# A change to a kernel

A Trainium2 kernel in Tile for eight cores. Each change is traced through the code before it is run; then its result is given, and at the end why.

## The inputs

From the reference program:

~~~python
kernel_name = 'mk_recurrent_d1_jaxref_r4_ee35cf'
_drawn_inputs = setup_float32
def setup_float32(seed: int=0):
    np.random.seed(seed)
    _w = jnp.asarray
    def _L0_attn_setup():
        import jax, jax.numpy as jnp
        import numpy as np
        N_HEADS = 16
        ROPE_BASE = 10000.0
        def _rope(x):
            B, L, H, Dh = x.shape
            half = Dh // 2
            inv_freq = 1.0 / ROPE_BASE ** (jnp.arange(0, half, dtype=jnp.float32) / half)
            ang = jnp.arange(L, dtype=jnp.float32)[:, None] * inv_freq[None, :]
            cos = jnp.concatenate([jnp.cos(ang), jnp.cos(ang)], axis=-1).astype(x.dtype)
            sin = jnp.concatenate([jnp.sin(ang), jnp.sin(ang)], axis=-1).astype(x.dtype)
            cos = cos[None, :, None, :]
            sin = sin[None, :, None, :]
            x1, x2 = (x[..., :half], x[..., half:])
            rot = jnp.concatenate([-x2, x1], axis=-1)
            return x * cos + rot * sin
        key = jax.random.key(0)
        k1, k2, k3 = jax.random.split(key, 3)
        B, L, D = (2, 512, 256)
        x = jax.random.normal(k1, (B, L, D), dtype=jnp.float32)
        w_qkv = jax.random.normal(k2, (3 * D, D), dtype=jnp.float32) * D ** (-0.5)
        w_out = jax.random.normal(k3, (D, D), dtype=jnp.float32) * D ** (-0.5)
        return {'x': x, 'w_qkv': w_qkv, 'w_out': w_out}
    _L0_attn_in = _L0_attn_setup()
    def _L0_ffn_setup():
        import jax, jax.numpy as jnp
        import numpy as np
        B, S, H, E, D = (4, 1024, 256, 8, 64)
        key = jax.random.key(0)
        k0, k1, k2, k3, k4 = jax.random.split(key, 5)
        scale_h = 1.0 / np.sqrt(H)
        scale_d = 1.0 / np.sqrt(D)
        return {'x': jax.random.normal(k0, (B, S, H), dtype=jnp.float32), 'gate_w': jax.random.normal(k1, (E, H), dtype=jnp.float32) * scale_h, 'wg': jax.random.normal(k2, (E, H, D), dtype=jnp.float32) * scale_h, 'wu': jax.random.normal(k3, (E, H, D), dtype=jnp.float32) * scale_h, 'wd': jax.random.normal(k4, (E, D, H), dtype=jnp.float32) * scale_d}
    _L0_ffn_in = _L0_ffn_setup()
    _d = {'L0_attn_x': _L0_attn_in['x'], 'L0_attn_w_qkv': _L0_attn_in['w_qkv'], 'L0_attn_w_out': _L0_attn_in['w_out'], 'L0_ffn_gate_w': _L0_ffn_in['gate_w'], 'L0_ffn_wg': _L0_ffn_in['wg'], 'L0_ffn_wu': _L0_ffn_in['wu'], 'L0_ffn_wd': _L0_ffn_in['wd']}
    _x0 = _d['L0_attn_x']
    _d['L0_attn_x'] = jax.random.normal(jax.random.fold_in(jax.random.key(0), 1), (2, 2048, 256), dtype=_x0.dtype)
    del _x0
    return _d
def setup_float32(seed=0):
    import zlib
    import numpy as np
    out = dict(_drawn_inputs(seed))
    spreads = {}
    factors = {}
    for name, (base, spread) in spreads.items():
        noise = np.random.default_rng([zlib.crc32(name.encode()), seed]).standard_normal(out[name].shape)
        drawn = base * np.exp(spread * noise) if base else spread * noise
        out[name] = jnp.asarray(drawn.astype(out[name].dtype))
    for name, factor in factors.items():
        out[name] = (out[name] * factor).astype(out[name].dtype)
    return out
def setup_inputs():
    return {k: jnp.asarray(v).astype(jnp.bfloat16) for k, v in setup_float32(0).items()}
~~~

## The kernel

This version passes the check below.

~~~python
import numpy as np
import ml_dtypes
import concourse.bass as bass
import concourse.tile as tile
from concourse import mybir
F32 = mybir.dt.float32
BF16 = mybir.dt.bfloat16
ALU = mybir.AluOpType
AF = mybir.ActivationFunctionType
AX = mybir.AxisListType
B, L, D = 2, 2048, 256
H, DH = 16, 16
E, FD = 8, 64
EPS = 1e-5
NCH = 4
RING = 3
RSUM_MIN, RSUM_MAX = 1e-36, 1e25
RUNS = [(0, 0, 512), (1, 0, 512), (2, 0, 256), (3, 0, 256), (2, 256, 256), (3, 256, 128), (3, 384, 64), (3, 448, 64)]
def input_shard_spec():
    return {"L0_attn_x": ("core_a", None, None)}
def _tables():
    half = DH // 2
    inv = (1.0 / np.float32(10000.0) ** (np.arange(half, dtype=np.float32) / half)).astype(np.float32)
    ang = np.arange(L, dtype=np.float32)[:, None] * inv[None, :]
    cos, sin = np.cos(ang), np.sin(ang)
    pos = np.arange(L).reshape(NCH, 128, 4).transpose(0, 2, 1).reshape(-1)
    c8, s8 = cos[pos].T, sin[pos].T
    c16, s16 = np.concatenate([c8, c8]), np.concatenate([s8, s8])
    tk = np.tile(np.concatenate([c16, s16]), (4, 1)).reshape(128, NCH, 512)
    cq = 0.25 * np.tile(np.concatenate([c16, c16]), (4, 1)).reshape(128, NCH, 512)
    sq = 0.25 * np.tile(np.concatenate([s16, s16]), (4, 1)).reshape(128, NCH, 512)
    tk = np.concatenate([tk, tk[:, :3]], axis=1)
    bf = ml_dtypes.bfloat16
    return tk.astype(bf), np.stack([cq, sq], axis=2).astype(bf)
def _expanders():
    keep = np.zeros((16, 16), np.float32)
    rot = np.zeros((16, 16), np.float32)
    for d in range(16):
        keep[d, d] = 1
    for d in range(8):
        rot[d + 8, d] = -1
        rot[d, d + 8] = 1
    out = np.zeros((4, 128, 128), np.float32)
    out[3] = np.eye(128)
    for h in range(4):
        for half in (0, 64):
            r, c = slice(half + h * 16, half + h * 16 + 16), h * 32
            for m, (a, b) in enumerate(((keep, keep), (rot, rot), (keep, rot))):
                out[m, r, c : c + 16] = a
                out[m, r, c + 16 : c + 32] = b
    return np.ascontiguousarray(out.transpose(1, 0, 2)).astype(ml_dtypes.bfloat16)
def _den_rows():
    sel = np.zeros((128, 260), np.float32)
    sel[:, 0:128] = np.eye(128)
    for m in range(128):
        sel[32 * (m // 32) + 16, 128 + m] = 1
    for h in range(4):
        sel[32 * h + 16, 256 + h] = 1
    return sel
def kernel(tc, ins, outs):
    nc = tc.nc
    x = ins["L0_attn_x"]
    wqkv, wout = ins["L0_attn_w_qkv"], ins["L0_attn_w_out"]
    gate, wg, wu, wd = (ins["L0_ffn_" + n] for n in ("gate_w", "wg", "wu", "wd"))
    out = outs[0]
    tk_np, cs_np = _tables()
    tk_d = nc.inline_tensor(tk_np, name="rope_k")
    cs_d = nc.inline_tensor(cs_np, name="rope_q")
    ex_d = nc.inline_tensor(_expanders(), name="expanders")
    sd_d = nc.inline_tensor(_den_rows(), name="den_rows")
    io_d = nc.inline_tensor(np.tile(np.arange(E, dtype=np.float32), (128, 4, 1)), name="iota_e")
    from contextlib import ExitStack
    with ExitStack() as es:
        const = es.enter_context(tc.sbuf_pool(name="const", bufs=1))
        work = es.enter_context(tc.sbuf_pool(name="work", bufs=2))
        pp = es.enter_context(tc.sbuf_pool(name="pp", bufs=6))
        ps_s = es.enter_context(tc.psum_pool(name="ps_s", bufs=RING))
        ps_o = es.enter_context(tc.psum_pool(name="ps_o", bufs=1))
        ps_m = es.enter_context(tc.psum_pool(name="ps_m", bufs=7 - 2 * RING))
        def misc(shape, dtype=F32):
            return ps_m.tile(shape, dtype, tag="m", name="m")
        pid = nc.sync.partition_id()
        xr = [const.tile([128, 4, 256], BF16, name=f"x{c}") for c in range(NCH)]
        w_sb = const.tile([128, 6, 256], BF16, name="w_sb")
        ex_sb = const.tile([128, 4, 128], BF16, name="ex_sb")
        ident = ex_sb[:, 3]
        tk = const.tile([128, NCH, 512], BF16, name="tk")
        cs = const.tile([128, 2, 512], BF16, name="cs")
        def load_x(c, ts=slice(0, 4)):
            off = nc.sync.snap(((pid + c) & 3) * 512)
            nc.sync.dma_start(
                out=xr[c][:, ts, :], in_=x[0, bass.ds(off, 512), :].rearrange("(p t) d -> p t d", t=4)[:, ts, :]
            )
        nc.scalar.dma_start(out=w_sb[:], in_=wqkv[:, :].rearrange("(b p) d -> p b d", p=128))
        load_x(0, slice(0, 2))
        load_x(0, slice(2, 4))
        nc.sync.dma_start(out=ex_sb[:], in_=ex_d[:, :, :])
        load_x(1)
        r = nc.sync.snap(pid & 3)
        nc.sync.dma_start(out=cs[:], in_=cs_d[:, bass.ds(r, 1), :, :].rearrange("p o a n -> p (o a) n"))
        nc.sync.dma_start(out=tk[:], in_=tk_d[:, bass.ds(r, NCH), :])
        for c in range(2, NCH):
            load_x(c)
        wout_sb = const.tile([128, 2, 256], BF16, name="wout_sb")
        nc.sync.dma_start(out=wout_sb[:], in_=wout[:, :].rearrange("(b p) d -> p b d", p=128))
        gate_sb = const.tile([E, 256], BF16, name="gate_sb")
        nc.sync.dma_start(out=gate_sb[:], in_=gate[:, :])
        iota = const.tile([128, 4, E], F32, name="iota")
        nc.sync.dma_start(out=iota[:], in_=io_d[:, :, :])
        selden = const.tile([128, 260], F32, name="selden")
        nc.sync.dma_start(out=selden[:], in_=sd_d[:, :])
        wg_sb = const.tile([128, 2, E, FD], BF16, name="wg_sb")
        wu_sb = const.tile([128, 2, E, FD], BF16, name="wu_sb")
        for kk in range(2):
            for src, dst in ((wg, wg_sb), (wu, wu_sb)):
                nc.sync.dma_start(
                    out=dst[:, kk], in_=src[:, kk * 128 : (kk + 1) * 128, :].rearrange("e p d -> p e d")
                )
        wd_sb = const.tile([128, 4, 256], BF16, name="wd_sb")
        nc.sync.dma_start(
            out=wd_sb[:], in_=wd[:, :, :].rearrange("e d h -> (e d) h").rearrange("(b p) h -> p b h", p=128)
        )
        mhalf = const.tile([128, 4], F32, name="mhalf")
        ones = const.tile([128, 512], BF16, name="ones")
        wx = [const.tile([128, 3, 2, 128], BF16, name=f"wx{g}") for g in range(4)]
        wvT = const.tile([128, 2, 256], BF16, name="wvT")
        woT = const.tile([128, 2, 256], BF16, name="woT")
        gwT = const.tile([128, 2, E], BF16, name="gwT")
        def expand_mm(g, ps, ms=range(3)):
            rows = slice(64 * (g % 2), 64 * (g % 2) + 64)
            for i, m in enumerate(ms):
                for kk in range(2):
                    nc.tensor.matmul(
                        ps[:, i, kk, :],
                        w_sb[rows, g // 2 + (2 if m == 2 else 0), kk * 128 : (kk + 1) * 128],
                        ex_sb[rows, m, :],
                        start=True,
                        stop=True,
                    )
        def expand(g):
            ps = ps_s.tile([128, 2, 512], F32, name="s")
            pv = ps[:].rearrange("p a (m k n) -> p (a m) k n", m=2, k=2)
            expand_mm(g, pv)
            return lambda: act_copy(wx[g][:], pv[:, 0:3])
        def expand_part(g, ms, extra=0):
            bank = misc([128, 512])
            warm(extra, bank[:])
            ps = bank[:, 0 : 256 * len(ms)].rearrange("p (m k n) -> p m k n", k=2, n=128)
            expand_mm(g, ps, ms)
            dve_copy(wx[g][:, ms.start : ms.stop], ps)
        def flip_mm(src, extra=0):
            bank = misc([128, 512])
            warm(extra, bank[:])
            ps = bank[:, 0:256].bitcast(BF16).rearrange("p (k n) -> p k n", k=2)
            for kk in range(2):
                for b in range(2):
                    nc.tensor.transpose(
                        ps[:, kk, b * 128 : (b + 1) * 128], src[:, b, kk * 128 : (kk + 1) * 128], ident
                    )
            return ps
        act_copy = lambda o, i: nc.scalar.copy(out=o, in_=i)
        dve_copy = lambda o, i: nc.vector.tensor_copy(out=o, in_=i)
        xnT = [const.tile([128, 2, 512], BF16, name=f"xnT{c}") for c in range(NCH)]
        va_all = const.tile([128, 16, H, 32], BF16, name="va")
        va = [va_all[:, 4 * c : 4 * c + 4] for c in range(NCH)]
        kT_all = const.tile([128, 4, NCH * 512], BF16, name="kT")
        kT = [[kT_all[:, g, c * 512 : c * 512 + 512] for c in range(NCH)] for g in range(4)]
        qT_all = const.tile([128, 4 * 512], BF16, name="qT")
        qT = [qT_all[:, g * 512 : g * 512 + 512] for g in range(4)]
        nmean0 = const.tile([128, 4], F32, name="nmean0")
        sts, mvs, rstds, xns = {}, {}, {}, {}
        def stats(c, ts=range(4)):
            if c not in sts:
                sts[c] = work.tile([128, 4, 6], F32, name="st")
            for t in ts:
                nc.vector.bn_stats(out=sts[c][:, t, :], in_=xr[c][:, t, :])
        def moments(c):
            st = sts.pop(c)
            mv = work.tile([128, 4, 2], F32, name="mv")
            for t in range(4):
                nc.vector.bn_aggr(out=mv[:, t, :], in_=st[:, t, :])
            nmean = work.tile([128, 4], F32, name="nmean")
            nc.vector.tensor_scalar(nmean[:], mv[:, :, 0], -1.0, None, ALU.mult)
            ve = work.tile([128, 4], F32, name="ve")
            rstd = work.tile([128, 4], F32, name="rstd")
            nc.gpsimd.tensor_scalar(ve[:], mv[:, :, 1], 1.0, EPS, ALU.mult, ALU.add)
            nc.gpsimd.tensor_tensor(out=rstd[:], in0=ve[:], in1=mhalf[:], op=ALU.pow)
            nmr = work.tile([128, 4], F32, name="nmr")
            nc.gpsimd.tensor_tensor(out=nmr[:], in0=nmean[:], in1=rstd[:], op=ALU.mult)
            rstds[c] = rstd, nmr
        mv0 = const.tile([128, 4, 2], F32, name="mv0")
        epst = const.tile([128, 1], F32, name="epst")
        mv1 = const.tile([128, 4, 2], F32, name="mv1")
        def stats_moments(c, mv, ts):
            st = work.tile([128, 4, 6], F32, name="st")
            for i, t in enumerate(ts):
                nc.vector.bn_stats(out=st[:, t, :], in_=xr[c][:, t, :])
                if i:
                    nc.vector.bn_aggr(out=mv[:, t - 1, :], in_=st[:, t - 1, :])
            nc.vector.bn_aggr(out=mv[:, ts[-1], :], in_=st[:, ts[-1], :])
        def root(var):
            std = work.tile([128, 4], F32, name="std")
            n = var.shape[1]
            nc.scalar.activation(std[:, 0:n], var, AF.Sqrt, bias=epst[:])
            return std[:, 0:n]
        def one_over(std):
            rstd = work.tile([128, 4], F32, name="rstd")
            nc.vector.reciprocal(rstd[:, 0 : std.shape[1]], std)
            return rstd
        xns[0] = [const.tile([128, 256], BF16, name=f"xn0_{t}") for t in range(4)]
        xns[1] = [const.tile([128, 256], BF16, name=f"xn1_{t}") for t in range(4)]
        nmean1 = const.tile([128, 4], F32, name="nmean1")
        def centred(c, t, rstd, eng=None):
            (eng or nc.gpsimd).tensor_scalar(
                xns[c][t][:], xr[c][:, t, :], (nmean0, nmean1)[c][:, t : t + 1], rstd, ALU.add, ALU.mult
            )
        def normed(c, engines="PPPP"):
            rstd, nmr = rstds.pop(c)
            xns[c] = xn = [const.tile([128, 256], BF16, name=f"xn{c}_{t}") for t in range(4)]
            for t in range(4):
                if engines[t] == "A":
                    nc.scalar.activation(
                        xn[t][:], xr[c][:, t, :], AF.Identity, bias=nmr[:, t : t + 1], scale=rstd[:, t : t + 1]
                    )
                else:
                    (nc.vector if engines[t] == "D" else nc.gpsimd).tensor_scalar(
                        xn[t][:], xr[c][:, t, :], rstd[:, t : t + 1], nmr[:, t : t + 1], ALU.mult, ALU.add
                    )
        def turn_mm(ps, xn, ts):
            for t in ts:
                for kk in range(2):
                    nc.tensor.transpose(
                        ps[:, kk, t * 128 : (t + 1) * 128], xn[t][:, kk * 128 : (kk + 1) * 128], ident
                    )
        def turn(c):
            ps = misc([128, 2, 512], BF16)
            turn_mm(ps, xns.pop(c), range(4))
            dve_copy(xnT[c][:], ps[:])
        def turn_first(spare):
            xn = xns.pop(0)
            ps = [misc([128, 2, 512], BF16), spare[:, 0:512].bitcast(BF16).rearrange("p (k n) -> p k n", k=2)]
            for i in range(2):
                turn_mm(ps[i], xn, (2 * i, 2 * i + 1))
            for i in range(2):
                cols = slice(i * 256, i * 256 + 256)
                dve_copy(xnT[0][:, :, cols], ps[i][:, :, cols])
        def project(dst, g, m, c, cols=slice(0, 512)):
            for kk in range(2):
                nc.tensor.matmul(dst, wx[g][:, m, kk, :], xnT[c][:, kk, cols], start=kk == 0, stop=kk == 1)
        def keys_mm(g, c, ps):
            project(ps[:], g, 2, c)
            def done():
                nc.vector.tensor_tensor(out=kT[g][c], in0=ps[:], in1=tk[:, c, :], op=ALU.mult)
            return done
        def keys(g, c):
            keys_mm(g, c, misc([128, 512]))()
        qtmps = {}
        def query_half(g, i):
            if i == 0:
                qtmps[g] = work.tile([128, 2, 512], F32, name="qtmp")
            ps = misc([128, 512])
            project(ps[:], g, i, 0)
            nc.vector.tensor_tensor(out=qtmps[g][:, i], in0=ps[:], in1=cs[:, i, :], op=ALU.mult)
            if i == 1:
                tmp = qtmps.pop(g)
                nc.gpsimd.tensor_tensor(out=qT[g], in0=tmp[:, 0], in1=tmp[:, 1], op=ALU.add)
        def values_mm(ps, c, ts):
            for i, t in enumerate(ts):
                for kk in range(2):
                    nc.tensor.matmul(
                        ps[:, i, :],
                        xnT[c][:, kk, t * 128 : (t + 1) * 128],
                        wvT[:, kk, :],
                        start=kk == 0,
                        stop=kk == 1,
                    )
        def values_out(ps, c, t0, n):
            dve_copy(
                va[c][:, t0 : t0 + n, :, 0:16].rearrange("p t h d -> p (t h) d"),
                ps.rearrange("p t (h d) -> p (t h) d", d=16),
            )
        def values(c, t2):
            ps = misc([128, 2, 256])
            values_mm(ps, c, (2 * t2, 2 * t2 + 1))
            values_out(ps[:], c, 2 * t2, 2)
        xT = const.tile([128, 2, 512], BF16, name="xT")
        oneh = const.tile([128, 4, E], F32, name="oneh")
        gsil = const.tile([128, 4, 256], F32, name="gsil")
        def router0():
            bank = misc([128, 512])
            warm(1, bank[:])
            ps = bank[:, 0:E].bitcast(BF16).rearrange("p (k n) -> p k n", k=2)
            for kk in range(2):
                nc.tensor.transpose(ps[:, kk, :], gate_sb[:, kk * 128 : (kk + 1) * 128], ident[0:E, 0:E])
            dve_copy(gwT[:], ps)
        def router1():
            ps = misc([128, 2, 512], BF16)
            for t in range(4):
                for kk in range(2):
                    nc.tensor.transpose(
                        ps[:, kk, t * 128 : (t + 1) * 128], xr[0][:, t, kk * 128 : (kk + 1) * 128], ident
                    )
            dve_copy(xT[:], ps[:])
        def router2():
            ps = misc([128, 5, E])
            for kk in range(2):
                nc.tensor.matmul(ps[:, 4, :], ones[:, 0:128], gwT[:, kk, :], start=kk == 0, stop=kk == 1)
            for t in range(4):
                for kk in range(2):
                    nc.tensor.matmul(
                        ps[:, t, :],
                        xT[:, kk, t * 128 : (t + 1) * 128],
                        gwT[:, kk, :],
                        start=kk == 0,
                        stop=kk == 1,
                    )
            raw = work.tile([128, 5, E], F32, name="raw")
            dve_copy(raw[:], ps[:])
            lg = work.tile([128, 4, E], F32, name="lg")
            for t in range(4):
                nc.vector.scalar_tensor_tensor(
                    out=lg[:, t, :],
                    in0=raw[:, 4, :],
                    scalar=nmean0[:, t : t + 1],
                    in1=raw[:, t, :],
                    op0=ALU.mult,
                    op1=ALU.add,
                )
            mx = work.tile([128, 4], F32, name="mx")
            nc.vector.tensor_reduce(out=mx[:], in_=lg[:], axis=AX.X, op=ALU.max)
            eq = work.tile([128, 4, E], F32, name="eq")
            nc.vector.tensor_tensor(
                out=eq[:], in0=lg[:], in1=mx[:].unsqueeze(2).to_broadcast([128, 4, E]), op=ALU.is_equal
            )
            nc.vector.scalar_tensor_tensor(
                out=eq[:], in0=eq[:], scalar=-float(E), in1=iota[:], op0=ALU.mult, op1=ALU.add
            )
            nc.vector.tensor_reduce(out=mx[:], in_=eq[:], axis=AX.X, op=ALU.min)
            nc.vector.tensor_tensor(
                out=oneh[:], in0=eq[:], in1=mx[:].unsqueeze(2).to_broadcast([128, 4, E]), op=ALU.is_equal
            )
        rgs, its, itTs = {}, {}, {}
        def expert_in(t, w):
            ps = misc([128, E, FD])
            for kk in range(2):
                nc.tensor.matmul(ps[:], xnT[0][:, kk, t * 128 : (t + 1) * 128], w[:, kk], start=kk == 0, stop=kk == 1)
            return ps
        def expert0(t):
            pg = expert_in(t, wg_sb)
            rgs[t] = rg = work.tile([128, E, FD], BF16, name="rg")
            nc.vector.scalar_tensor_tensor(
                out=rg[:],
                in0=pg[:],
                scalar=0.0,
                in1=oneh[:, t, :].unsqueeze(2).to_broadcast([128, E, FD]),
                op0=ALU.max,
                op1=ALU.mult,
            )
        def expert1(t):
            pu = expert_in(t, wu_sb)
            rg = rgs.pop(t)
            ru = work.tile([128, E, FD], BF16, name="ru")
            nc.vector.tensor_tensor(out=ru[:], in0=rg[:], in1=pu[:], op=ALU.mult)
            its[t] = it = work.tile([128, E * FD], BF16, name="it")
            nc.gpsimd.tensor_tensor(
                out=it[:], in0=ru[:].rearrange("p e d -> p (e d)"), in1=rg[:].rearrange("p e d -> p (e d)"), op=ALU.mult
            )
        def expert2(t0):
            ps = misc([128, 2, 4, 128], BF16)
            for i in range(2):
                it = its.pop(t0 + i)
                for b in range(4):
                    nc.tensor.transpose(ps[:, i, b, :], it[:, b * 128 : (b + 1) * 128], ident)
            itTs[t0] = itT = work.tile([128, 2, 4, 128], BF16, name="itT")
            dve_copy(itT[:], ps[:])
        ymoe = const.tile([128, 4, 256], F32, name="ymoe")
        def expert3(t0):
            itT = itTs.pop(t0)
            py = misc([128, 2, 256])
            for i in range(2):
                for b in range(4):
                    nc.tensor.matmul(py[:, i, :], itT[:, i, b, :], wd_sb[:, b, :], start=b == 0, stop=b == 3)
            dve_copy(ymoe[:, t0 : t0 + 2, :], py[:])
        def silu():
            th = const.tile([128, 4, 256], F32, name="th")
            nc.scalar.activation(th[:], ymoe[:], AF.Tanh, scale=0.5)
            nc.vector.scalar_tensor_tensor(
                out=gsil[:], in0=th[:], scalar=1.0, in1=ymoe[:], op0=ALU.add, op1=ALU.mult
            )
        attT_all = const.tile([128, 2 * 512], BF16, name="attT")
        attT = [attT_all[:, m * 512 : m * 512 + 512] for m in range(2)]
        atts = const.tile([128, 2, 4, 2, 4, 16], BF16, name="atts")
        qab = const.tile([128, 2, 512], BF16, name="qab")
        def score_mm(s, g, q0, qw, banks, j, qs=None):
            qs = qs or [qT[g]]
            for n, q in enumerate(qs):
                for b, (kts, h) in enumerate(banks):
                    rows = slice(32 * h, 32 * h + 32)
                    c, t = divmod(kts[j], 4)
                    nc.tensor.matmul(
                        s[:, b, j * qw : (j + 1) * qw],
                        kT[g][c][rows, t * 128 : (t + 1) * 128],
                        q[rows, q0 : q0 + qw],
                        start=n == 0,
                        stop=n == len(qs) - 1,
                    )
        def exp_tile(s):
            p = pp.tile([128, 2, 512], BF16, name="p")
            nc.scalar.activation(p[:], s[:], AF.Exp)
            return p
        def mix_mm(o, p, g, q0, qw, banks, j):
            cols = slice(q0, q0 + qw) if g == 0 else slice(0, qw)
            for b, (kts, h) in enumerate(banks):
                c, t = divmod(kts[j], 4)
                nc.tensor.matmul(
                    o[32 * h : 32 * h + 32, cols],
                    va[c][:, t, 4 * g + h, :],
                    p[:, b, j * qw : (j + 1) * qw],
                    start=kts[j] == 0 and (g, q0) != (0, 256),
                    stop=kts[j] == 15,
                    tile_position=(0, 32 * h),
                )
        def mix_turned(o, p, g, qw, banks, j):
            for b, (kts, h) in enumerate(banks):
                c, t = divmod(kts[j], 4)
                p0 = 64 * (h // 2)
                nc.tensor.matmul(
                    o[p0 : p0 + 64, h % 2, :],
                    p[:, b, j * qw : (j + 1) * qw],
                    va[c][:, t, 4 * g + h, :],
                    start=(kts[j], h % 2) == (0, 0),
                    stop=(kts[j], h % 2) == (15, 1),
                    tile_position=(0, p0),
                )
        oTs = {}
        rsum = const.tile([128, 4, 4, 4], F32, name="rsum")
        safe = const.tile([128, 8], BF16, name="safe")
        def in_range_few(i, rd):
            rows, n = slice(0, rd.shape[0]), rd.shape[1]
            hi = work.tile([128, n], F32, name="hi")
            nc.vector.tensor_scalar(hi[rows], rd, RSUM_MAX, None, ALU.is_le)
            nc.vector.scalar_tensor_tensor(
                out=safe[rows, i : i + n], in0=rd, scalar=RSUM_MIN, in1=hi[rows], op0=ALU.is_ge, op1=ALU.mult
            )
        def in_range():
            hi = work.tile([128, 1], F32, name="hi")
            lo = work.tile([128, 1], F32, name="lo")
            rd = rsum[:].rearrange("p g t h -> p (g t h)")
            nc.vector.tensor_reduce(out=hi[:], in_=rd, axis=AX.X, op=ALU.max)
            nc.vector.tensor_reduce(out=lo[:], in_=rd, axis=AX.X, op=ALU.min)
            nc.vector.tensor_scalar(hi[:], hi[:], RSUM_MAX, None, ALU.is_le)
            nc.vector.scalar_tensor_tensor(
                out=safe[:, 0:1], in0=lo[:], scalar=RSUM_MIN, in1=hi[:], op0=ALU.is_ge, op1=ALU.mult
            )
        def close_copy(o, g, q0, qw):
            oTs[g, q0] = oT = work.tile([128, qw], F32, name="oT")
            dve_copy(oT[:], o)
        def close_div(g, q0, qw, extra=0):
            oT = oTs.pop((g, q0))
            nq, n = max(qw // 128, 1), min(qw, 128)
            rows = slice(0, n)
            bank = misc([128, 512])[:]
            warm(extra, bank)
            ps = bank[rows, 0 : nq * 128].rearrange("p (t h d) -> p t h d", t=nq, h=4)
            for t in range(nq):
                nc.tensor.transpose(
                    ps[:, t].rearrange("p h d -> p (h d)"), oT[:, t * 128 : t * 128 + n], selden[:, 0:128]
                )
            rd = rsum[rows, g, q0 // 128 : q0 // 128 + nq, :]
            nc.vector.reciprocal(rd, ps[:, :, :, 16])
            nc.vector.tensor_tensor(
                out=atts[rows, g // 2, q0 // 128 : q0 // 128 + nq, g % 2],
                in0=ps[:, :, :, 0:16],
                in1=rd.unsqueeze(3).to_broadcast([n, nq, 4, 16]),
                op=ALU.mult,
            )
            return rd
        def close_turn(m, q0, qw, extra=0):
            bank = misc([128, 512])[:]
            warm(extra, bank)
            ps = bank[:, 0:256].bitcast(BF16)
            n = min(qw, 128)
            for t in range(max(qw // 128, 1)):
                nc.tensor.transpose(
                    ps[:, t * 128 : t * 128 + n],
                    atts[0:n, m, q0 // 128 + t].rearrange("p g h d -> p (g h d)"),
                    ident[0:n, 0:n],
                )
            dve_copy(attT[m][:, q0 : q0 + qw], ps[:, 0:qw])
        def turn_half():
            bank = misc([128, 512])[:]
            warm(2, bank)
            ps = bank[0:64, 0:32].bitcast(BF16)
            rows = slice(64, 128)
            nc.tensor.transpose(
                ps, atts[rows, 1, 3, 0].rearrange("p h d -> p (h d)"), ident[rows, rows], tile_position=(64, 0)
            )
            dve_copy(attT[1][0:64, 448:512], ps)
        def close_last(o):
            rd = work.tile([128, 2], F32, name="rd2")
            nc.vector.reciprocal(rd[:], o[:, :, 16])
            at = work.tile([128, 2, 16], BF16, name="at")
            nc.vector.tensor_tensor(
                out=at[:], in0=o[:, :, 0:16], in1=rd[:].unsqueeze(2).to_broadcast([128, 2, 16]), op=ALU.mult
            )
            in_range_few(1, rd[:])
            ps = ps_s.tile([128, 2, 1024], BF16, tag="s", name="s")
            for p0 in (0, 64):
                rows, c0 = slice(p0, p0 + 64), 64 + p0 // 2
                nc.tensor.transpose(
                    ps[c0 : c0 + 32, 0, 0:64],
                    at[rows].rearrange("p h d -> p (h d)"),
                    ident[rows, rows],
                    tile_position=(p0, c0),
                )
            dve_copy(attT[1][64:128, 448:512], ps[64:128, 0, 0:64])
        fin = [const.tile([128, nt, 256], BF16, name=f"fin{i}") for i, nt in enumerate((2, 1, 1))]
        fin.append(const.tile([128, 1, 264], BF16, name="fin3"))
        pys = {}
        def out_mm(q0, n, ms=range(2)):
            t, p0 = divmod(q0, 128)
            for m in ms:
                nc.tensor.matmul(
                    pys[t][p0 : p0 + n],
                    attT[m][:, q0 : q0 + n],
                    woT[:, m, :],
                    start=m == 0,
                    stop=m == 1,
                    tile_position=(0, p0),
                )
        def out_sum(q0, n):
            t, rows = q0 // 128, slice(q0 % 128, q0 % 128 + n)
            i, k = {0: (0, 0), 128: (0, 1), 256: (1, 0), 384: (2, 0), 448: (3, 0)}[q0]
            sg = work.tile([128, 256], BF16, name="sg")
            nc.vector.tensor_tensor(out=sg[rows], in0=pys[t][rows], in1=gsil[rows, t, :], op=ALU.mult)
            nc.vector.tensor_tensor(out=fin[i][rows, k, 0:256], in0=sg[rows], in1=xr[0][rows, t, :], op=ALU.add)
        def finish(q0, n, extra=0):
            bank = misc([128, 512])
            warm(extra, bank[:])
            pys[q0 // 128] = bank[:, 0:256]
            out_mm(q0, n)
            out_sum(q0, n)
        every = [const.tile([128, 8, 256 * nt], BF16, name=f"every{i}") for i, nt in enumerate((2, 1, 1))]
        every.append(const.tile([128, 8, 264], BF16, name="every3"))
        def gather():
            parts = []
            for i, (q0, qw) in enumerate(((0, 256), (256, 128), (384, 64), (448, 64))):
                t0, nt = q0 // 128, max(1, qw // 128)
                rows = slice(q0 % 128, q0 % 128 + min(qw, 128))
                mine = fin[i][rows].rearrange("p t d -> p (t d)")
                parts.append((every[i][rows], mine, rows, slice(t0, t0 + nt)))
            with tc.collective(
                replica_groups=[list(range(8))], shared_outs=[dst for dst, _, _, _ in parts], sems=len(parts)
            ) as cc:
                for sem, (dst, mine, _, _) in zip(cc.sems, parts):
                    cc.remote_dma_broadcast_einops(dst, mine, remote_sem=sem, repeat="R p f -> S p R f")
                for sem, (dst, _, _, _) in zip(cc.sems, parts):
                    cc.wait_inc(sem, 16, acquire=[dst])
            for dst, _, rows, ts in parts:
                nt = ts.stop - ts.start
                nc.sync.dma_start(
                    out=out[:, :, :].rearrange("b (r p t) d -> p (b r) t d", r=4, t=4)[rows, :, ts, :],
                    in_=dst[:, :, 0 : nt * 256].rearrange("p r (t d) -> p r t d", d=256),
                )
        hmask = const.tile([128, 4], F32, name="hmask")
        at_all = const.tile([128, 2 * 4 * 128], BF16, name="at_all")
        def slow_head(qs, ks, vs):
            ss = [ps_s.tile([128, 2, 512], F32, name="s") for _ in range(2)]
            nmx = work.tile([128, 3], F32, name="nmx")
            for c in range(NCH):
                nc.tensor.matmul(
                    ss[c // 2][:, c % 2, :], qs[:], ks[:, c * 512 : c * 512 + 512], start=True, stop=True
                )
            for j in range(2):
                nc.vector.tensor_reduce(
                    out=nmx[:, j : j + 1], in_=ss[j][:].rearrange("p a n -> p (a n)"), axis=AX.X, op=ALU.max
                )
            nc.vector.tensor_tensor(out=nmx[:, 2:3], in0=nmx[:, 0:1], in1=nmx[:, 1:2], op=ALU.max)
            nc.vector.tensor_scalar(nmx[:, 2:3], nmx[:, 2:3], -1.0, None, ALU.mult)
            o = ps_o.tile([128, 32], F32, tag="o", name="o")
            for j in range(2):
                p = pp.tile([128, 2, 512], BF16, name="p")
                nc.scalar.activation(p[:], ss[j][:], AF.Exp, bias=nmx[:, 2:3])
                pt = misc([128, 8, 128], BF16)
                for k in range(8):
                    nc.tensor.transpose(pt[:, k, :], p[:, k // 4, (k % 4) * 128 : (k % 4) * 128 + 128], ident)
                pts = work.tile([128, 8, 128], BF16, name="pts")
                dve_copy(pts[:], pt[:])
                for k in range(8):
                    kt = 8 * j + k
                    nc.tensor.matmul(o[:], pts[:, k, :], vs[:, kt, :], start=kt == 0, stop=kt == 15)
            rd = work.tile([128, 1], F32, name="rd1")
            nc.vector.reciprocal(rd[:], o[:, 16:17])
            at = work.tile([128, 16], BF16, name="at1")
            nc.vector.tensor_scalar(at[:], o[:, 0:16], rd[:], None, ALU.mult)
            return at
        def slow_path():
            with tc.For_i(0, 64, 1) as i:
                qs = work.tile([128, 128], BF16, name="qs")
                ks = work.tile([128, NCH * 512], BF16, name="ks")
                vs = work.tile([128, 16, 32], BF16, name="vs")
                nc.gpsimd.tensor_tensor(
                    out=qs[:],
                    in0=qT_all[:, bass.ds((i & 60) * 32, 128)],
                    in1=hmask[:, bass.ds(i & 3, 1)].to_broadcast([128, 128]),
                    op=ALU.mult,
                )
                nc.gpsimd.tensor_copy(
                    out=ks[:], in_=kT_all[:].rearrange("p g n -> p (g n)")[:, bass.ds((i & 48) * 128, NCH * 512)]
                )
                nc.gpsimd.tensor_copy(
                    out=vs[:],
                    in_=va_all[:].rearrange("p t h d -> p t (h d)")[:, :, bass.ds((i & 48) * 8 + (i & 3) * 32, 32)],
                )
                at = slow_head(qs, ks, vs)
                nc.gpsimd.tensor_copy(
                    out=at_all[:, bass.ds((i & 32) * 16 + (i & 12) * 32 + (i & 16) * 4 + (i & 3) * 16, 16)], in_=at[:]
                )
            with tc.For_i(0, 8, 1) as i:
                at = work.tile([128, 128], BF16, name="at2")
                nc.gpsimd.tensor_copy(out=at[:], in_=at_all[:, bass.ds(i * 128, 128)])
                ps = misc([128, 128], BF16)
                nc.tensor.transpose(ps[:], at[:], ident)
                turned = work.tile([128, 128], BF16, name="turned")
                dve_copy(turned[:], ps[:])
                nc.gpsimd.tensor_copy(out=attT_all[:, bass.ds(i * 128, 128)], in_=turned[:])
            for q0, n in ((0, 128), (128, 128), (256, 128), (384, 64), (448, 64)):
                finish(q0, n)
            gather()
        def later(f, *args):
            return lambda: f(*args)
        def warm(n, ps=None):
            if ps is None:
                ps = misc([128, 512])[:]
            for _ in range(n):
                nc.tensor.matmul(ps, ones[:, 0:128], ones[:], start=True, stop=True)
        ET = mybir.EngineType
        es.enter_context(tc.manual_schedule(engines={ET.PE, ET.DVE, ET.Pool, ET.Activation}))
        nc.gpsimd.memset(ones[:], 1.0)
        nc.gpsimd.memset(epst[:], EPS)
        nc.gpsimd.memset(mhalf[:], -0.5)
        nc.gpsimd.memset(rsum[:, 3, 3, :], 1.0)
        nc.gpsimd.memset(safe[:], 1.0)
        for c in range(NCH):
            nc.gpsimd.memset(va[c][:, :, :, 16:32], 1.0)
        junk = const.tile([128, 2], F32, name="junk")
        nc.scalar.activation(junk[:, 0:1], epst[:], AF.Sqrt)
        warm(9)
        copies = [expand(0), expand(1)]
        wv_ps = flip_mm(w_sb[:, 4:6, :])
        stats_moments(0, mv0, range(4))
        std = root(mv0[:, :, 1])
        nc.gpsimd.tensor_scalar(nmean0[:], mv0[:, :, 0], -1.0, 0.0, ALU.mult, ALU.add)
        act_copy(wvT[:], wv_ps)
        spare = ps_s.tile([128, 1024], F32, tag="s", name="s")
        warm(3, spare[:, 0:512])
        for f in copies:
            f()
        stats_moments(1, mv1, range(1))
        rstd = one_over(std)
        for t in range(4):
            centred(0, t, rstd[:, t : t + 1], nc.vector if t < 2 else None)
        st = work.tile([128, 4, 6], F32, name="st")
        nc.vector.bn_stats(out=st[:, 1, :], in_=xr[1][:, 1, :])
        turn_first(spare)
        nc.vector.bn_aggr(out=mv1[:, 1, :], in_=st[:, 1, :])
        std = root(mv1[:, 0:2, 1])
        nc.scalar.activation(junk[:, 1:2], epst[:], AF.Exp)
        nc.gpsimd.tensor_scalar(nmean1[:, 0:2], mv1[:, 0:2, 0], -1.0, 0.0, ALU.mult, ALU.add)
        def rope(dst, ps, table):
            nc.vector.tensor_tensor(out=dst, in0=ps, in1=table, op=ALU.mult)
        halves = [slice(0, 256), slice(256, 512)]
        qps = [ps_s.tile([128, 2, 512], F32, name="s") for _ in range(2)]
        kps = [misc([128, 256])[:], qps[1][:, 1, 0:256]]
        for i, cols in enumerate(halves):
            for m, ps in enumerate((qps[i][:, 0, 0:256], qps[i][:, 0, 256:512], kps[i])):
                project(ps, 0, m, 0, cols)
        def roped(i, between=None):
            cols = halves[i]
            for m in range(2):
                rope(qab[:, m, cols], qps[i][:, 0, m * 256 : m * 256 + 256], cs[:, m, cols])
            if between:
                between()
            rope(kT[0][0][:, cols], kps[i], tk[:, 0, cols])
        def chunk1():
            rstd = one_over(std)
            for t in range(2):
                centred(1, t, rstd[:, t : t + 1])
            stats_moments(1, mv1, range(2, 4))
            nc.gpsimd.tensor_scalar(nmean1[:, 2:4], mv1[:, 2:4, 0], -1.0, 0.0, ALU.mult, ALU.add)
            ve = work.tile([128, 4], F32, name="ve")
            rstd = work.tile([128, 4], F32, name="rstd")
            nc.gpsimd.tensor_scalar(ve[:, 0:2], mv1[:, 2:4, 1], 1.0, EPS, ALU.mult, ALU.add)
            nc.gpsimd.tensor_tensor(out=rstd[:, 0:2], in0=ve[:, 0:2], in1=mhalf[:, 0:2], op=ALU.pow)
            ps = misc([128, 2, 256])
            values_mm(ps, 0, range(2))
            ps1 = ps_o.tile([128, 2, 256], F32, tag="o", name="o")
            values_mm(ps1, 0, range(2, 4))
            roped(1, later(score, [2, 3]))
            values_out(ps[:], 0, 0, 2)
            for t in range(2):
                centred(1, 2 + t, rstd[:, t : t + 1], nc.vector)
            values_out(ps1[:], 0, 2, 2)
            turn(1)
            stats(2, range(2))
        def wo_flip():
            nc.vector.tensor_scalar(woT[:], flip_mm(wout_sb, 2), 0.5, None, ALU.mult)
        def k(g, c):
            return later(keys, g, c)
        def q(g, i):
            return later(query_half, g, i)
        def v(c, t2):
            return later(values, c, t2)
        def e(n, t):
            return later((expert0, expert1, expert2, expert3)[n], t)
        def n(c):
            return later(turn, c)
        def div(*args):
            return later(close_div, *args)
        def back(*args):
            return later(close_turn, *args)
        hot = later(warm, 2)
        def fin_mm(q0):
            return later(finish, q0, 128, 1)
        side = [[k(0, 1)], [k(1, 0)], [v(1, 0)], [v(1, 1)], [n(2)], [k(0, 2)], [v(2, 0)], [n(3)]]
        side += [[k(0, 3)], [v(2, 1)], [q(1, 0)], [v(3, 0)], [q(1, 1)], [v(3, 1)], [k(1, 1)], [router1]]
        x2a, x3a = (later(expand_part, g, range(2), 1) for g in (2, 3))
        x2b = later(expand_part, 2, range(2, 3))
        side += [[div(0, 0, 512, 1)], [x2a], [router2], [later(expand_part, 3, range(2, 3), 1)], [k(1, 2)], [k(1, 3)], [e(0, 0)], [e(1, 0)]]
        side += [[q(2, 0)], [q(2, 1)], [e(0, 1)], [k(2, 0)], [x3a], [k(2, 1)], [k(2, 2)], [k(2, 3)]]
        side += [[div(1, 0, 512)], [q(3, 0)], [q(3, 1)], [e(1, 1)], [k(3, 0)], [k(3, 1)], [e(0, 2)], [k(3, 2)]]
        side += [[div(2, 0, 256, 2)], [e(2, 0)], [k(3, 3)], [e(1, 2)], [e(0, 3)], [e(1, 3)], [e(3, 0)], [e(2, 2)]]
        side += [[div(3, 0, 256, 2)], [back(1, 0, 256, 4)], [wo_flip], [e(3, 2)], [back(0, 0, 512, 2)]]
        side += [[fin_mm(0)], [fin_mm(128)], [hot]]
        side += [[div(2, 256, 256, 2)], [turn_half], [hot], [div(3, 256, 128, 2)]]
        early = {15: router0, 18: x2b}
        tiles = []
        for g, q0, qw in RUNS:
            nkb = 512 // qw
            tl = [
                (g, q0, qw, [(list(range(m * nkb, (m + 1) * nkb)), h) for h in (hh, hh + 1)])
                for m in range(16 // nkb)
                for hh in (0, 2)
            ]
            if g == 0:
                tl[0:4] = [(0, qh, 256, [([0, 1], h) for h in (hh, hh + 1)]) for qh in (0, 256) for hh in (0, 2)]
            if q0 == 448:
                tl = [(*t[:3], [(t[3][0][0], h) for h in hs]) for t, hs in zip(tl, ((0, 2), (1, 3), (0, 2), (1, 3)))]
            tiles += [(*t, i == 0, i >= len(tl) - 2) for i, t in enumerate(tl)]
        def tail1():
            in_range()
            in_range_few(3, close_div(3, 384, 64, 2)[:, 0])
        def tail2():
            pys[3] = misc([128, 256])
            out_mm(384, 64)
            out_mm(448, 64, (0,))
            out_sum(384, 64)
        o = None
        side += [[fin_mm(256)], [tail1], [], []]
        scored = {}
        def score(ids):
            ids = [i for i in ids if i < len(tiles)]
            for i in ids:
                scored[i] = ps_s.tile([128, 2, 512], F32, name="s")
            for i in ids:
                g, q0, qw, banks, _, _ = tiles[i]
                for j in range(512 // qw):
                    score_mm(scored[i], g, q0, qw, banks, j, [qab[:, 0], qab[:, 1]] if i < 5 else None)
        roped(0)
        score([0, 1])
        chunk1()
        nc.gpsimd.tensor_tensor(out=qT[0], in0=qab[:, 0], in1=qab[:, 1], op=ALU.add)
        for i in range(0, len(tiles), 2):
            b = i // 2
            g, q0, qw, banks, opens, closes = tiles[i]
            p = [exp_tile(scored.pop(i)), exp_tile(scored.pop(i + 1))]
            if b == 53:
                silu()
            score({0: [4], 1: [6]}.get(b, [i + 3, i + 4]))
            if b in early:
                early[b]()
            if b == 60:
                close_turn(1, 256, 128)
            if b == 62:
                close_turn(1, 384, 64)
            if opens:
                o = ps_o.tile([128, qw if b else 512] if b < 62 else [128, 2, 32], F32, tag="o", name="o")[:]
            if b < 62:
                for j in range(512 // qw):
                    for kk in range(2):
                        mix_mm(o, p[kk], g, q0, qw, tiles[i + kk][3], j)
            else:
                for kk in range(2):
                    for j in range(512 // qw):
                        mix_turned(o, p[kk], g, qw, tiles[i + kk][3], j)
                    if (b, kk) == (62, 0):
                        tail2()
            if closes and b < 63:
                close_copy(o, g, q0, qw)
            if b == 0:
                score([5])
            for f in side[b]:
                f()
            if b == 0:
                stats(2, (2, 3))
                moments(2)
                normed(2)
            if b == 2:
                stats(3, range(2))
            if b == 3:
                stats(3, (2, 3))
                moments(3)
                normed(3)
                nc.gpsimd.memset(hmask[:], 0.0)
                for h in range(4):
                    nc.gpsimd.memset(hmask[32 * h : 32 * h + 32, h : h + 1], 1.0)
        close_last(o)
        count = ps_s.tile([128, 2, 512], F32, name="s")
        nc.tensor.matmul(count[:, 0, 0:8], ones[:, 0:128], safe[:], start=True, stop=True)
        out_mm(448, 64, (1,))
        nc.vector.tensor_scalar(fin[3][64:128, 0, 256:264], count[64:128, 0, 0:8], 127.5, None, ALU.is_ge)
        out_sum(448, 64)
        gather()
        worst = const.tile([128, 1], BF16, name="worst")
        nc.vector.tensor_reduce(out=worst[64:128], in_=every[3][64:128, :, 256:264], axis=AX.XY, op=ALU.min)
        nc.tensor.matmul(count[0:1, 1, 0:1], worst[64:128], ones[64:128, 0:1], start=True, stop=True)
        unsafe = const.tile([128, 1], mybir.dt.int32, name="unsafe")
        nc.vector.tensor_scalar(unsafe[0:1], count[0:1, 1, 0:1], 63.5, None, ALU.is_lt)
        flag = nc.values_load(unsafe[0:1], min_val=0, max_val=1)
        with tc.If(flag > 0, preferred_fallthrough_block=False):
            slow_path()
~~~

## The check

Each version is built for the chip and then run in the instruction-level simulator with its race detector on. The run must end, and the outputs must be finite and agree with the reference within bounds. A version can fail by a data race, a semaphore race, a deadlock, NaN or inf, wrong values, a read of memory that it has not written, or a refusal by the build. The simulator fills memory that was never written with NaN and refuses most reads of bytes that still belong to an earlier tile. Tile gives a tile its slot at its first write; tiles of one tag take their slots in the order in which the code first writes them, while other ready work may be reordered; a deadlock over slots is found when the kernel is built.

## Change 1, to the kernel above

~~~diff
--- before.py
+++ after.py
@@ -660,7 +660,7 @@
         rstd = one_over(std)
         for t in range(4):
             centred(0, t, rstd[:, t : t + 1], nc.vector if t < 2 else None)
-        st = work.tile([128, 4, 6], F32, name="st")
+        st = const.tile([128, 4, 6], F32, name="st1")
         nc.vector.bn_stats(out=st[:, 1, :], in_=xr[1][:, 1, :])
         turn_first(spare)
         nc.vector.bn_aggr(out=mv1[:, 1, :], in_=st[:, 1, :])
@@ -686,21 +686,24 @@
             rstd = one_over(std)
             for t in range(2):
                 centred(1, t, rstd[:, t : t + 1])
-            stats_moments(1, mv1, range(2, 4))
+            nc.vector.bn_stats(out=st[:, 2, :], in_=xr[1][:, 2, :])
+            ps = misc([128, 2, 256])
+            values_mm(ps, 0, range(2))
+            ps1 = ps_o.tile([128, 2, 256], F32, tag="o", name="o")
+            values_mm(ps1, 0, range(2, 4))
+            roped(1, later(score, [2, 3, 4]))
+            nc.vector.bn_stats(out=st[:, 3, :], in_=xr[1][:, 3, :])
+            for t in (2, 3):
+                nc.vector.bn_aggr(out=mv1[:, t, :], in_=st[:, t, :])
             nc.gpsimd.tensor_scalar(nmean1[:, 2:4], mv1[:, 2:4, 0], -1.0, 0.0, ALU.mult, ALU.add)
             ve = work.tile([128, 4], F32, name="ve")
             rstd = work.tile([128, 4], F32, name="rstd")
             nc.gpsimd.tensor_scalar(ve[:, 0:2], mv1[:, 2:4, 1], 1.0, EPS, ALU.mult, ALU.add)
             nc.gpsimd.tensor_tensor(out=rstd[:, 0:2], in0=ve[:, 0:2], in1=mhalf[:, 0:2], op=ALU.pow)
-            ps = misc([128, 2, 256])
-            values_mm(ps, 0, range(2))
-            ps1 = ps_o.tile([128, 2, 256], F32, tag="o", name="o")
-            values_mm(ps1, 0, range(2, 4))
-            roped(1, later(score, [2, 3]))
             values_out(ps[:], 0, 0, 2)
+            values_out(ps1[:], 0, 2, 2)
             for t in range(2):
                 centred(1, 2 + t, rstd[:, t : t + 1], nc.vector)
-            values_out(ps1[:], 0, 2, 2)
             turn(1)
             stats(2, range(2))
         def wo_flip():
@@ -776,7 +779,7 @@
             p = [exp_tile(scored.pop(i)), exp_tile(scored.pop(i + 1))]
             if b == 53:
                 silu()
-            score({0: [4], 1: [6]}.get(b, [i + 3, i + 4]))
+            score({0: [], 1: [6]}.get(b, [i + 3, i + 4]))
             if b in early:
                 early[b]()
             if b == 60:
~~~

### Trace

1. The diff in order.
   - Hunk 1: `st` moves from `work` (tag `st`, 2 bufs) to `const` as `st1`, [128,4,6] F32, 96 bytes a partition.
   - Hunk 2: `stats_moments(1, mv1, range(2, 4))` becomes two `bn_stats` into `st[:, 2]` and `st[:, 3]`, with two `bn_aggr` after `roped(1, ...)`. The value matmuls move ahead of the Pool arithmetic, `values_out(ps1...)` moves ahead of `centred`, and the score list grows from [2, 3] to [2, 3, 4] (tag `s`, 3 slots of two banks).
   - Hunk 3: at b = 0 the list [4] becomes [].

2. Does `st1` have a writer for each slice read? Slice 1 is written and aggregated at top level; slices 2 and 3 are written in `chunk1` before `for t in (2, 3)` aggregates them. `chunk1` never assigns `st`, so it sees the enclosing tile. `xr[1]` was loaded whole. That part holds.

3. Is `mv1[:, 2:4]` ready for the Pool lines? Both `bn_aggr` precede `nmean1[:, 2:4]` and `ve` in the code, so Tile adds the waits. `centred(1, 2)` and `centred(1, 3)` follow `rstd`, and `turn(1)` follows all four. No stale read arises.

4. Do the reordered value outputs upset the single `m` slot or the `o` bank? `kps[0]` is the `m` tile read by `roped(0)`; `ps` follows it and is released by `values_out(ps[:], 0, 0, 2)` before `turn(1)` takes the slot. `ps1` in `ps_o` is released by its own copy before b = 0 opens `o`. The sequence per tag is as before.

5. Which tile is number 4? For g = 0, qw = 512 and nkb = 1, `tl` holds m = 0..15 with hh = 0, 2. `tl[0:4]` is replaced by four tiles with `[0, 1]` keys, standing for m = 0 and 1. Index 4 is therefore m = 2, hh = 0: kts = [2], heads 0 and 1, q0 = 0, qw = 512. In `score_mm`, `divmod(2, 4)` gives c = 0, t = 2, so the stationary operand is `kT[0][0][rows, 256:384]`, rows 0:32 and 32:64. By contrast tiles 2 and 3 use kts 0 and 1, columns 0:256, with query columns 256:512.

6. Who writes `kT[0][0]` columns 256:384, and when? `roped(0)` writes `halves[0]`, columns 0:256. `roped(1, between)` runs the two ropes into `qab[:, m, 256:512]`, then `if between: between()`, and only then `rope(kT[0][0][:, cols], kps[i], ...)` for columns 256:512. The lambda passed now contains score 4. So the matmul that reads columns 256:384 is issued before the sole write of them. `qab` is complete by then, so the moving operand is sound; the keys are not.

7. Could Tile put the write first anyway? It follows the code order: a read then a write of the same bytes is a write-after-read edge, so the DVE rope is made to wait for the PE read. The dependency enforces the wrong order on every schedule. No race remains, since the pair is ordered.

8. Does that edge close a slot cycle first? Before scoring, `qps[0]`, `qps[1]` and `spare` occupy the three slots. Score 0 takes the slot of `spare`, score 1 that of `qps[0]`. `qps[1]` is released only by the key rope, which now waits for score 4. Score 2 can take the slot freed by exp 0, score 3 that of exp 1, and score 4 that of exp 2. ACT has no work between those exps, and `p` has 6 slots, so exp 2 needs only score 2. If slots are taken as they free, no cycle forms; a fixed rotation onto the slot of `qps[1]` would make one, and the printed lines do not fix that choice.

9. What do the bytes hold? `kT_all` is a `const` tile with one buffer, and its columns 256:512 for g = 0 have no other writer before this. They are unwritten, and the simulator fills them with NaN. The scores of tile 4 would carry it through the exp into the output.

10. Hunk 3 is consistent with hunk 2: score 4 exists once, and `scored.pop(4)` at b = 2 finds it.

11. Ranking: the unwritten read of step 6 is certain on every schedule that gets past slot allocation; the slot deadlock is only possible; NaN onward is its consequence. The forecast is a failure on the read of key columns 256:384 before they are written.

Verdict before the run: it reads memory that it has not written, or goes out of bounds (chance of passing: 4 in 100).

### Result

The version read memory that it had not written, or went out of bounds.

~~~text
concourse.bass_interp.WorkerFailure: Worker process crashed during simulation: 1 (exit code 1), 2 (exit code 1), 3 (exit code 1), 4 (exit code 1), 5 (exit code 1), 6 (exit code 1), 7 (exit code 1), 8 (exit code 1)
Worker 1 raised RuntimeError: Attempt to read data for sbuf tensor kT_161 (id: 35) accessed memory that's uninitialized
(The other workers' errors are in this exception's `raised`, and on stderr.)
~~~

## Trying a fix

Step 6 found it: `kT_161` (id 35), reported by worker 1, is the tile behind `kT[0][0]`. Tile 4 reads columns 256:384 inside `between()`, before their key rope. Scoring it directly after `roped(1, ...)` supplies the write and keeps it ahead of b = 0.

~~~diff
--- before.py
+++ after.py
@@ -692,5 +692,6 @@
             ps1 = ps_o.tile([128, 2, 256], F32, tag="o", name="o")
             values_mm(ps1, 0, range(2, 4))
-            roped(1, later(score, [2, 3, 4]))
+            roped(1, later(score, [2, 3]))
+            score([4])
             nc.vector.bn_stats(out=st[:, 3, :], in_=xr[1][:, 3, :])
             for t in (2, 3):
~~~

The key rope now precedes score 4 and no longer waits for it, so columns 256:384 hold keys. Scores 2, 3 and 4 need three `s` slots: those of `qps[1]`, tile 0 and tile 1. The key rope, exp 0 and exp 1 free them, and none needs score 4 or later matmuls. The remaining risk is a slot wait raised at build, since both exps come later in the code; it seems small. Chance of passing: 90 in 100.

The patched version passed the check.

The run confirms that the read of unwritten keys is gone and that the build finds no slot deadlock with score 4 traced before both exps; the patched version was not run on a chip. The patch cures the fault. It gives up only issuing score 4 ahead of the key rope; score 4 still precedes b = 0. Hunks 1 and 3 and the moved value outputs passed only together, so none is proven alone.

## Why change 1 failed

The rule comes from Tile, which derives its waits from the order of the code: a read written ahead of the only write stays ahead of it. Before the change, only tiles 2 and 3 stood in `between()`, with keys that `roped(0)` had written, and score 4 came at b = 0.

A chip would be harmed (not run): stale SBUF bytes would enter tile 4's scores for heads 0 and 1, with no error required. The guard around `slow_path` tests only the range of the denominators' reciprocals.

The trace in hindsight. The forecast was right. Step 6 decided it, and step 5 supplied the index; both hold. Step 8 left a slot cycle open because "the printed lines do not fix that choice"; the workers reached simulation, so the build found no deadlock. In the patched version the rope no longer waits for score 4, so that edge is gone too. The NaN path of step 9 was never reached, since the simulator refused the read first.

To carry over. When a read is moved earlier, into a callback or otherwise, work out which bytes it reads and check that the code writes every one of them before that point; a buffer that is written in parts may be ready for one reader and not for the next. Tile keeps the code's read-before-write order, so it will not repair a read issued too early.
